# A change to a kernel

A Trainium2 kernel in raw Bass. Each change is traced through the code before it is run; then its result is given, and at the end why.

## The inputs

The reference program's inputs, by name, type and shape:

~~~text
x: float32 [4, 512, 512]
ctx_2048: float32 [4, 512, 512]
mask_BxS2_bk0: bool [4, 512]
L0_attn_q_w: float32 [512, 512]
L0_attn_q_b: float32 [512]
L0_attn_kv_w: float32 [1024, 512]
L0_attn_kv_b: float32 [1024]
L0_attn_o_w: float32 [512, 512]
L0_xattn_gamma: float32 []
L0_ffn_w_gate: float32 [2048, 512]
L0_ffn_w_up: float32 [2048, 512]
L0_ffn_w_down: float32 [512, 2048]
L1_attn_Wqkv: float32 [512, 1536]
L1_attn_bqkv: float32 [1536]
L1_attn_Wo: float32 [512, 512]
L1_attn_bo: float32 [512]
L1_ffn_gate_up_packed: int32 [2816, 64]
L1_ffn_gate_up_scales: float16 [4, 2816]
L1_ffn_down_packed: int32 [512, 176]
L1_ffn_down_scales: float16 [11, 512]
~~~

## The kernel

This version passes the check below. Parts that the changes do not touch are left out, as marked.

~~~python
from contextlib import ExitStack
import concourse.bass as bass
import numpy as np
from concourse import mybir
F32 = mybir.dt.float32
F32R = mybir.dt.float32r
BF16 = mybir.dt.bfloat16
F16 = mybir.dt.float16
I32 = mybir.dt.int32
U32 = mybir.dt.uint32
U8 = mybir.dt.uint8
U16 = mybir.dt.uint16
# ... lines 13 to 15 left out
P = 128
B, S, D = 4, 512, 512
NT = S // P
NF = D // P
# ... lines 20 to 26 left out
    def sbuf(self, name, shape, dt=F32, side="left"):
        return self.tiles.enter_context(self.nc.sbuf_tensor(f"{self.stage}_{name}", shape, dt, side=side))
# ... lines 29 to 31 left out
class Past:
    def __init__(self, norm, names, sems):
        self.norm, self.names, self.sems = norm, names, sems
    def over(self, eng):
        eng.wait_ge(self.norm.summed, B * NT)
# ... lines 37 to 47 left out
def transpose_tiles(pe, bank, source, ident, tiles=4):
    for k in range(tiles):
        last = pe.transpose(bank[:, k * P:(k + 1) * P], source[:, k, :], ident)
    return last
def split_matmuls(pe, bank, lhs, rhs, tiles, before=None):
# ... lines 53 to 56 left out
        last = pe.matmul(bank, lhs(a, k), rhs(c, k), start=n == 0, stop=n == len(steps) - 1)
# ... lines 58 to 75 left out
class Norm:
    def __init__(self, m, X, tiles):
        self.X, self.stats, self.mean_var = X, tiles.stats, tiles.mean_var
        self.var, self.rstd, self.power = tiles.var, tiles.rstd, tiles.power
        self.power_set, self.summed, self.measured, self.averaged, self.var_ready, self.rstd_ready, self.normed = (
            m.sem(n) for n in ("power_set", "summed", "measured", "averaged", "var_ready", "rstd_ready", "normed"))
    def constants(self, dve):
        dve.memset(self.power[:], -0.5).then_inc(self.power_set, 1)
    def statistics(self, dve, b, t):
        wait_apart(dve, self.power_set, (self.summed, b * NT + t + 1))
# ... lines 86 to 96 left out
    def root(self, pool, b):
        pool.wait_ge(self.var_ready, b + 1)
        pool.tensor_tensor(self.rstd[:], self.var[:], self.power[:], ALU.pow).then_inc(self.rstd_ready, 1)
class TileNorm:
    def __init__(self, m, X, tiles):
        self.X, self.stats, self.mean_var = X, tiles.stats, tiles.mean_var
        self.var, self.rstd, self.power = tiles.var, tiles.rstd, tiles.power
        self.power_set, self.summed, self.measured, self.averaged, self.var_ready, self.rstd_ready, self.normed = (
            m.sem(n) for n in ("power_set", "summed", "measured", "averaged", "var_ready", "rstd_ready", "normed"))
# ... lines 106 to 110 left out
    def statistics(self, dve, b, t):
# ... lines 112 to 114 left out
        wait_apart(dve, self.power_set, (self.summed, b * NT + t + 1))
# ... lines 116 to 118 left out
    def root(self, pool, b, t):
        if not there(b, t):
            return
        i = t % NT
        wait_tile(pool, self.averaged, b, t)
        pool.tensor_scalar(self.var[:, i:i + 1], self.mean_var[:, i, 1:2], LN_EPS, None, ALU.add).then_inc(self.var_ready, 1)
        wait_tile(pool, self.var_ready, b, t)
        pool.tensor_tensor(self.rstd[:, i:i + 1], self.var[:, i:i + 1], self.power[:, 0:1], ALU.pow).then_inc(self.rstd_ready, 1)
# ... lines 127 to 149 left out
def rope_attention(nc, block, names, pairs, x_in, xT_in, qk_wT, v_w, o_wT, qk_bias, qk_bias_turned, v_bias, cos, sin, X, norm_tiles, banks, ident):
    NQ = 2 * NF
    with ExitStack() as ctx:
        m = Memory(nc, ctx, names, "rope")
        wT = m.sbuf("wT", [P, 2, NF, 2, D], F32R)
        xt = m.sbuf("xt", [P, NF, S])
# ... lines 156 to 160 left out
        cosT = m.sbuf("cosT", [P, 2, S])
        sinT = m.sbuf("sinT", [P, 2, S])
        xT = m.sbuf("xT", [P, 2, NF, S], F32R)
        rot = m.sbuf("rot", [P, 2, 2, S])
        qk = m.sbuf("qk", [P, 2, S])
        qkT = m.sbuf("qkT", [P, 2, NQ, S], F32R)
        v = m.sbuf("v", [P, 2, NT, D], F32R)
        probs = m.sbuf("probs", [P, NT, S])
        pT = m.sbuf("pT", [P, 2, NT, S], F32R)
# ... lines 170 to 172 left out
        norm = Norm(m, X, norm_tiles)
# ... lines 174 to 201 left out
        out_ready, inverted = m.sem("out_ready"), m.sem("inverted")
        def freed(kind, b, i):
            return {"qk": (qk_rotated, b * NQ + i + 1), "fold": (fold_low, i + 1), "bias": (bias_kept, 1),
                    "v": (v_biased, b * NT + i + 1), "scores": (probs_ready, b * NT + i + 1),
                    "out": (norm.summed, b * NT + i + 1)}[kind]
# ... lines 207 to 244 left out
        def _(pool):
# ... lines 246 to 256 left out
            for b in range(B):
                for o in range(NQ):
# ... lines 259 to 261 left out
                    if b and o == 5:
                        norm.root(pool, b - 1)
# ... lines 264 to 321 left out
        def _(dve):
# ... lines 323 to 332 left out
            def rotate(b, o):
# ... lines 334 to 339 left out
                for half in range(2):
                    to = slice(64 * half, 64 * half + 64)
                    at = slice(64 - 64 * half, 128 - 64 * half)
# ... lines 343 to 353 left out
            for b in range(B):
# ... lines 355 to 394 left out
                for t in range(NT):
                    dve.wait_ge(out_ready, b * NT + t + 1)
                    dve.scalar_tensor_tensor(out=X[:, b, t, :], in0=bank("out", b, t)[:], scalar=inverse[:, t:t + 1],
                                             in1=X[:, b, t, :], op0=ALU.mult, op1=ALU.add).then_inc(norm.summed, 1)
        @block.tensor
        def _(pe):
# ... lines 401 to 443 left out
            for b in range(B):
# ... lines 445 to 463 left out
                for t in range(NT):
                    pe.wait_ge(p_low, b * NT + t + 1)
                    split_matmuls(pe, take("out", b, t), lambda a, k: pT[:, a, t, k * P:(k + 1) * P],
                                  lambda a, k: v[:, a, k], NT).then_inc(out_ready, 1)
        return Past(norm, names, m.sems)
class TernaryWeights:
# ... lines 470 to 473 left out
    def __init__(self, nc, ctx, names):
# ... lines 475 to 483 left out
        self.ones_set, self.summed, self.totals, self.spread, self.measured, self.rated, self.clipped, self.kept = (
            m.sem(n) for n in ("ones_set", "summed", "totals", "spread", "measured", "rated", "clipped", "kept"))
# ... lines 486 to 494 left out
    def sum(self, act, n, half, junk=None):
# ... lines 496 to 498 left out
        act.wait_ge(self.summed, 2 * n + half)
        act.activation(junk, self.chunks[n][:, half * 1024:half * 1024 + 1024], ACT.Abs,
                       accum_out=self.sums[:, w, 2 * c + half:2 * c + half + 1]).then_inc(self.summed, 1)
    def total(self, dve, of, n):
        dve.wait_ge(self.summed, 8 * of.stop)
        dve.tensor_reduce(self.sums2[:, of], self.sums[:, of], AX, ALU.add).then_inc(self.totals, 1)
    def means(self, dve, of, bank, n):
        dve.wait_ge(self.spread, n)
# ... lines 507 to 535 left out
class HeadPairs:
# ... lines 537 to 550 left out
    def load(self, sp, g):
        b, pair = divmod(g, NT)
        for half in range(2):
            for h in range(2):
                to, at = slice(64 * half, 64 * half + 64), slice(64 * h, 64 * h + 64)
# ... lines 556 to 576 left out
def head_attention(nc, block, names, past, pairs, start, ctxT_in, gamma_in, w_ternary, weights, X, norm_tiles, banks, ident):
# ... lines 578 to 589 left out
    with ExitStack() as ctx:
# ... lines 591 to 593 left out
        cT = m.sbuf("cT", [P, 2, NF, S])
# ... lines 595 to 599 left out
        spread = m.sbuf("spread", [P, 2, D])
# ... lines 601 to 604 left out
        norm = TileNorm(m, X, norm_tiles)
# ... lines 606 to 609 left out
        inverted, o_ready, spread_ready, spread_kept, scaled = (
            m.sem(n) for n in ("inverted", "o_ready", "spread_ready", "spread_kept", "scaled"))
# ... lines 612 to 646 left out
        def _(pool):
# ... lines 648 to 650 left out
            def add(g):
                b, pair = divmod(g, NT)
                pool.wait_ge(scaled, g + 1)
                pool.tensor_tensor(X[:, b, pair, :], part[:, g % 2], X[:, b, pair, :], ALU.add).then_inc(norm.summed, 1)
            for g in range(PAIRS + 1):
# ... lines 656 to 658 left out
                if g == 0:
                    past.norm.root(pool, B - 1)
# ... lines 661 to 664 left out
                norm.root(pool, 0, g - 2)
        @block.scalar
        def _(act):
            past.over(act)
            for n in range(ALL + TILES + 1):
# ... lines 670 to 683 left out
                if k == 0 and g >= 2:
# ... lines 685 to 688 left out
                    act.activation(spread[:, j % 2], banks[7][:], ACT.Copy).then_inc(spread_kept, 1)
# ... lines 690 to 698 left out
        def _(dve):
            past.over(dve)
            norm.constants(dve)
            for n in range((PAIRS + 1) * TILES + 2):
# ... lines 703 to 727 left out
                if k == 1 and 2 <= g <= PAIRS + 1:
                    j = g - 2
                    dve.wait_ge(o_ready, j + 1)
                    dve.wait_ge(spread_kept, j + 1)
                    if j >= 2:
                        dve.wait_ge(norm.summed, j - 1)
                    dve.tensor_tensor(part[:, j % 2], banks[5 + j % 2][:], spread[:, j % 2], ALU.mult).then_inc(scaled, 1)
# ... lines 735 to 752 left out
        def _(pe):
            for n in range(ALL + TILES):
# ... lines 755 to 765 left out
                if g == MEANS and k == 3:
                    pe.wait_ge(weights.ones_set, 1)
                    pe.wait_ge(weights.totals, 1)
                    pe.wait_ge(spread_kept, g - 1)
                    pe.matmul(banks[7][:, 0:2], weights.ones[:], weights.sums2[:, 0:2], start=True,
                              stop=True).then_inc(weights.spread, 1)
# ... lines 772 to 780 left out
                if g >= 1 and k in (4, 6):
# ... lines 782 to 794 left out
                    if f0 == 2:
# ... lines 796 to 798 left out
                        if j >= 1:
                            pe.wait_ge(spread_kept, j)
# ... lines 801 to 818 left out
        self.weights, self.hadamard, self.X, self.banks, self.ident = weights, hadamard, X, banks, ident
# ... lines 820 to 853 left out
    def turn_q(self, pe, t, bank=None):
# ... lines 855 to 860 left out
    def keep_q(self, act, t, bank=None):
# ... lines 862 to 864 left out
class CausalStart:
# ... lines 866 to 871 left out
    def __init__(self, nc, names, begin, top, gpsimd_copies, wqkv, qk_bias, X, banks, ident):
        m = self.m = Memory(nc, None, names, "causal_start")
        self.nc, self.begin, self.end, self.top, self.bottom = nc, begin, begin, top, top
        self.wqkv, self.qk_bias, self.X, self.banks, self.ident = wqkv, qk_bias, X, banks, ident
# ... lines 876 to 878 left out
        self.xT = self.right("xT", [P, 2, NF, S])
        self.qk = self.left("qk", [P, 2, 2, S], F32R)
# ... lines 881 to 888 left out
        self.qS, self.kS = self.left("qS", [P, 2, GH, S], F32R), self.left("kS", [P, 2, GH, S], F32R)
# ... lines 890 to 982 left out
def ternary_ffn(nc, block, names, past, start, then, w_ternary, weights, X, norm_tiles, banks, ident):
# ... lines 984 to 990 left out
    with ExitStack() as ctx:
# ... lines 992 to 1006 left out
        norm = TileNorm(m, X, norm_tiles)
# ... lines 1008 to 1061 left out
        def _(pool):
            past.over(pool)
            for t in range(TILES):
# ... lines 1065 to 1070 left out
                if t == 0:
                    past.norm.root(pool, 0, TILES - 1)
                if t == 4:
                    past.clear(pool, norm.var_ready)
                norm.root(pool, 0, t - 3)
# ... lines 1076 to 1082 left out
            for t in (LAST - 2, LAST - 1):
                norm.root(pool, 0, t)
        @block.scalar
        def _(act):
            past.over(act)
            SUM_AT = ((0, 0), (0, 1), (0, 2), (0, 3), (1, 0), (1, 1), (1, 2), (1, 3))
            def silus(t, c):
# ... lines 1090 to 1095 left out
                if (t, c) in SUM_AT:
                    n, half = divmod(SUM_AT.index((t, c)), 2)
                    weights.sum(act, 8 + n, half, y[:, 0:1024])
# ... lines 1099 to 1184 left out
        def _(dve):
# ... lines 1186 to 1228 left out
            def add_down(t):
# ... lines 1230 to 1233 left out
                dve.scalar_tensor_tensor(out=x, in0=banks[4][:], scalar=down_step[:, t % NT:t % NT + 1], in1=x,
                                         op0=ALU.mult, op1=ALU.add).then_inc(norm.summed, 1)
# ... lines 1236 to 1328 left out
        def _(pe):
# ... lines 1330 to 1378 left out
            def down(t):
# ... lines 1380 to 1383 left out
                else:
                    pe.wait_ge(norm.summed, t)
# ... lines 1386 to 1392 left out
            def step(t):
                gate_up(t, 0)
                if t == 2:
                    pe.wait_ge(weights.totals, 2)
                    pe.matmul(banks[4][:, 0:1], weights.ones[:], weights.sums2[:, 2:3], start=True,
                              stop=True).then_inc(weights.spread, 1)
# ... lines 1399 to 1416 left out
                down(t - 3)
            pe.wait_ge(start.had_loaded, 16)
            for t in range(-1, TILES):
                step(t)
            turn_y(LAST - 2)
            turn_z(LAST - 1)
            down(LAST - 2)
            products(LAST - 1)
            turn_z(LAST)
            then.project(pe, 0)
            products(LAST)
            turn_y(LAST - 1)
            then.project(pe, 1)
            down(LAST - 1)
            turn_y(LAST)
            down(LAST)
        return Past(norm, names, m.sems)
def causal_attention(nc, block, names, past, first, start, v_bias, wo, bo_row, later, own_head, X, norm_tiles, banks, ident):
    DH, GH = first.DH, first.GH
    GROUPS = B * NF
    STEPS = 11
    MASKED = first.MASKED
    TILE = (3, 3, 3, 3, 2, 2, 2, 2, 1, 1, 0)
    FIRST = (0, 1, 2, 3, 0, 1, 2, 3, 0, 2, 0)
    HEADS = (1, 1, 1, 1, 1, 1, 1, 1, 2, 2, 4)
    UNITS = ((3, 0), (3, 1), (3, 2), (3, 3), (2, 0), (2, 1), (2, 2), (1, 0), (1, 1), (0, 0))
    NU = len(UNITS) + 1
    ROW = (0, 4, 7, 9)
    TURN = (5, 6, 7, 8, 9, 10, 11, 12, 13, 14, 15)
    BY_ACT = (1, 3, 4, 5, 7, 8, 9)
# ... lines 1447 to 1453 stand in the diff
    LATER = (NT - 1) * GH
    with ExitStack() as ctx:
        m = Memory(nc, ctx, names, "causal")
        first.room(m)
        wH, wL, xT, qS, kS = first.wH, first.wL, first.xT, first.qS, first.kS
        mask, lowest, neg, total, weight = first.mask, first.lowest, first.neg, first.total, first.weight
        count, extra, inverse, v_column, wT = first.count, first.extra, first.inverse, first.v_column, first.weightT
        step_in = first.step_in
        w_o = m.sbuf("w_o", [P, NF, D])
        o_bias = m.sbuf("o_bias", [P, D])
        v = m.sbuf("v", [P, NT, D])
        probs = m.sbuf("probs", [P, GH * 9 * P])
        pT = m.sbuf("pT", [P, 10, GH, P])
# ... lines 1467 to 1473 stand in the diff
        at_tile = (None, 7 * GH * P, 4 * GH * P, 0)
        def probs_of(i):
            if i == 0:
                return probs_of(2)[:, :, 0:P]
            return probs[:, at_tile[i]:at_tile[i] + (i + 1) * GH * P].rearrange("p (h s) -> p h s", h=GH)
        wo_loaded, consts, counts, bias_ready, bias_kept, biased = (
            m.sem(n) for n in ("wo_loaded", "consts", "counts", "bias_ready", "bias_kept", "biased"))
        x_turned, x_high, x_low, qk_ready, qk_low = first.x_turned, first.x_high, first.x_low, first.qk_ready, first.qk_low
        v_ready, v_kept, sums_ready, tails_kept = (m.sem(n) for n in ("v_ready", "v_kept", "sums_ready", "tails_kept"))
        (q_stacked, k_stacked) = first.stacked
        scores_ready, masked, tops_ready, neg_ready, probs_ready, p_turned, kept_by_act, kept_by_dve = (
            m.sem(n) for n in ("scores_ready", "masked", "tops_ready", "neg_ready", "probs_ready", "p_turned",
                               "kept_by_act", "kept_by_dve"))
        weights_ready, counted, wholed, inverted, spread_ready, spread_kept = (
            m.sem(n) for n in ("weights_ready", "counted", "wholed", "inverted", "spread_ready", "spread_kept"))
        values_done, o_ready, o_scaled, out_ready = (m.sem(n) for n in ("values_done", "o_ready", "o_scaled", "out_ready"))
        later_tiles = slice(0, LATER)
        padded = weight[:, 0:(NT - 1) * LATER].rearrange("p (i c) -> p i c", c=LATER)
        own_columns = weight[:].rearrange("p (i c) -> p i c", c=LATER + GH)[:, :, 0:GH]
        def by_tile(columns):
            return columns.rearrange("p (i h) -> p i h", h=GH)
        def late(G):
            return 0
        def bank_of(G, j):
            return banks[7 if j and G % NF in (1, 0) else 6]
        def exps_done(n):
            G, k = divmod(n, STEPS)
            return G * NT * GH + sum(HEADS[:k + 1])
        def unit_kept(n):
            G, u = divmod(n, NU)
# ... lines 1504 to 1519 left out
        def _(sp):
# ... lines 1521 to 1523 left out
            sp.dma_start(w_o[:], rows(wo)).then_inc(wo_loaded, 16)
# ... lines 1525 to 1527 left out
            for G in range(1, GROUPS):
                stack(sp, G, 0, 0)
                stack(sp, G, 1, 0)
                if G == NF + 5:
                    past.clear(sp, norm.var_ready)
            sp.wait_ge(qk_ready, 2 * GROUPS)
            start.load(sp)
        @block.gpsimd
        def _(pool):
            past.over(pool)
            past.norm.root(pool, 0, B * NT - 1)
            for i in range(NT):
                pool.memset(count[:, i * GH:(i + 1) * GH], float(P * (NT - 1 - i))).then_inc(counts, 1)
            pool.memset(weight[:], 0.0).then_inc(counts, 1)
            for n in (4, 5, 6, 7):
                first.kv_lows(pool, n)
            stack(pool, 1, 0, 1)
            first.kv_lows(pool, 9)
            stack(pool, 1, 1, 1)
            first.kv_lows(pool, 11)
            for G in range(1, GROUPS + 1):
                b, g = divmod(G, NF)
                if G % NF in (2, 0):
                    past_b = (G - 1) // NF
                    if G == 2:
                        pool.wait_ge(past.norm.normed, B * NT)
                        pool.wait_ge(bias_kept, 1)
                    pool.wait_ge(x_turned, (past_b + 1) * NF)
                    pool.wait_ge(scores_ready, (G - 1) * STEPS + 1)
                    for t in (0, 1) if G % NF else (2, 3):
                        pool.tensor_tensor(X[:, past_b, t, :], X[:, past_b, t, :], o_bias[:], ALU.add).then_inc(biased, 1)
# ... lines 1559 to 1566 stand in the diff
            def x_highs(b, f, bank):
                act.wait_ge(x_turned, b * NF + f + 1)
                act.activation(xT[:, 0, f], banks[bank][:], ACT.Copy).then_inc(x_high, 1)
            def keep(G, u):
                act.wait_ge(p_turned, G * NU + u + 1)
                act.wait_ge(values_done, G)
                i, j = UNITS[u]
                act.activation(pT[:, ROW[j] + i - j].rearrange("p h t -> p (h t)"), banks[3 + (G * NU + u) % 2][:],
                               ACT.Copy).then_inc(kept_by_act, 1)
            def keep_v(b, t):
                act.wait_ge(v_ready, b * NT + t + 1)
                act.wait_ge(values_done, b * NF)
                act.activation(v[:, t], banks[6 + t % 2][:], ACT.Copy).then_inc(v_kept, 1)
            def exps(n):
                G = n // STEPS
                view, i, h, heads, columns = tile(n)
                act.wait_ge(neg_ready, n + 1)
                if i == 0:
                    act.wait_ge(p_turned, G * NU + 5)
                elif G:
                    act.wait_ge(p_turned, (G - 1) * NU + (None, 9, 10, 4)[i])
                for one in range(heads):
                    at = columns.start + one
                    act.activation(probs_of(i)[:, h + one], view[:, one], ACT.Exp, bias=neg[:, G % 2, at:at + 1],
                                   accum_out=total[:, G % 2, at:at + 1]).then_inc(probs_ready, 1)
            def own_weights(G):
                act.wait_ge(*((counted, G) if G else (counts, NT + 1)))
                act.activation(own_columns, by_tile(neg[:, G % 2, later_tiles]), ACT.Exp,
                               bias=lowest[:, 0:1]).then_inc(weights_ready, 1)
            def keep_spread(G):
                act.wait_ge(spread_ready, G + 1)
                if G >= 1:
                    act.wait_ge(o_scaled, G)
                act.activation(spread[:], banks[7][:], ACT.Copy).then_inc(spread_kept, 1)
# ... lines 1601 to 1623 left out
        def _(dve):
# ... lines 1625 to 1645 left out
                dve.wait_ge(masked, n + 1)
                if i == NT - 1:
                    dve.tensor_reduce(neg[:, G % 2, columns], view, AX, ALU.max, negate=True).then_inc(neg_ready, 1)
                else:
                    dve.tensor_reduce(neg[:, G % 2, columns], view, AX, ALU.max, negate=True).then_inc(tops_ready, 1)
                    dve.wait_ge(tops_ready, G * (STEPS - GH) + k - GH + 1)
                    dve.tensor_scalar(neg[:, G % 2, columns], neg[:, G % 2, columns], -MASKED, None,
                                      ALU.min).then_inc(neg_ready, 1)
            def invert(G):
                if G == 0:
                    dve.wait_ge(counts, NT + 1)
                dve.wait_ge(weights_ready, G + 1)
                dve.tensor_tensor(by_tile(extra[:, later_tiles]), own_columns, by_tile(count[:, later_tiles]),
                                  ALU.mult).then_inc(counted, 1)
                dve.wait_ge(counted, G + 1)
                dve.wait_ge(probs_ready, (G + 1) * NT * GH)
                old = total[:, G % 2]
                dve.tensor_tensor(old[:, later_tiles], old[:, later_tiles], extra[:, later_tiles],
                                  ALU.add).then_inc(wholed, 1)
                dve.wait_ge(wholed, G + 1)
                if G >= 1:
                    dve.wait_ge(spread_ready, G)
                dve.reciprocal(inverse[:], old).then_inc(inverted, 1)
            def keep_bias():
                dve.wait_ge(bias_ready, 1)
                dve.tensor_tensor(o_bias[:], banks[5][:], bo, ALU.add).then_inc(bias_kept, 1)
            def keep_weights(G):
                dve.wait_ge(p_turned, (G + 1) * NU)
                dve.wait_ge(o_ready, G)
                dve.tensor_copy(wT[0:LATER], banks[3 + ((G + 1) * NU - 1) % 2][0:LATER, 0:(NT - 1) * P]).then_inc(kept_by_dve, 1)
# ... lines 1676 to 1684 stand in the diff
                dve.tensor_tensor(tails, banks[5][0:LATER], own, ALU.mult).then_inc(tails_kept, 1)
            def add_output(b, t):
                dve.wait_ge(biased, (b + 1) * NT)
                dve.wait_ge(out_ready, b * NT + t + 1)
                dve.tensor_tensor(X[:, b, t, :], banks[OUT[t][1]][:], X[:, b, t, :], ALU.add).then_inc(norm.summed, 1)
            for n in range(GROUPS * STEPS + 11):
                G, k = divmod(n, STEPS)
                b, g = divmod(G, NF)
                for u in (u for u in range(1, NU - 1) if u not in BY_ACT):
                    if (k - TURN[u] - 1) % STEPS == 0 and 0 <= (n - TURN[u] - 1) // STEPS < GROUPS:
                        keep((n - TURN[u] - 1) // STEPS, u)
                if G < GROUPS:
                    tops(n)
                    if k == TURN[0] + 1:
                        keep(G, 0)
# ... lines 1700 to 1706 stand in the diff
                if n == 0:
                    past.norm.statistics(dve, 0, B * NT - 1)
                if n in (1, 2, 3):
                    past.norm.scale(dve, 0, B * NT - 4 + n)
                if n == 7:
                    keep_bias()
                if g == 1 and k == SUMS + 1 and G < GROUPS:
                    keep_tails(b)
                for f in range(NF):
                    if b + 1 < B and n - b * NF * STEPS == 2 * STEPS + TURN_X[f][0] + 1:
                        x_lows(b + 1, f, TURN_X[f][1])
                if G >= 1:
                    if k == TURN[NU - 1] + 1 - STEPS:
                        keep_weights(G - 1)
                    if k == SPREAD + 2:
                        scale_output(G - 1)
                if G >= 1 and k == INVERT:
# ... lines 1724 to 1734 stand in the diff
            for t in range(NT):
                dve.wait_ge(out_ready, (B - 1) * NT + t + 1)
                dve.tensor_tensor(X[:, B - 1, t, :], banks[6 + t % 2][:], X[:, B - 1, t, :], ALU.add).then_inc(norm.summed, 1)
        @block.tensor
        def _(pe):
            w = (wH, wL)
            def turn_x(b, f, bank):
                if b == 1 and f == 0:
                    pe.wait_ge(past.norm.normed, B * NT)
# ... lines 1744 to 1749 stand in the diff
            def project(G, j, n):
                at = slice(j * D + G % NF * P, j * D + (G % NF + 1) * P)
                a, c = PASSES[n]
                if n == 0:
                    if G < NF:
                        first.wait_split(pe, j, G)
                    pe.wait_ge(x_high, (G // NF + 1) * NF)
                    pe.wait_ge(x_low, G // NF * NF + 3)
                    if bank_of(G, j) is banks[7]:
                        pe.wait_ge(spread_kept, max(G - 2, 0))
                    elif j and bank_of(G, 0) is banks[6]:
                        pe.wait_ge(qk_low, 2 * G + j)
                    else:
                        pe.wait_ge(qk_low, 2 * G)
                    if G % NF == 2 and j == 0:
                        pe.wait_ge(v_kept, G // NF * NT + 3)
                if n == 1:
                    pe.wait_ge(x_low, (G // NF + 1) * NF)
                for k in range(NF):
                    last = pe.matmul(bank_of(G, j)[:], w[a][:, k, at], xT[:, c, k], start=n == 0 and k == 0, stop=n == 2 and k == NF - 1)
                if n == 2:
                    last.then_inc(qk_ready, 1)
            def project_v(b, t):
                if b == 0:
                    first.wait_split(pe, 2, NF - 1)
                if t % 2:
                    pe.wait_ge(spread_kept, b * NF)
                else:
                    pe.wait_ge(qk_low, 2 * (b * NF + 2))
                if t >= 2:
                    pe.wait_ge(v_kept, b * NT + t - 1)
                split_matmuls(pe, banks[6 + t % 2][:], lambda a, k: xT[:, a, k, t * P:(t + 1) * P],
                              lambda a, k: w[a][:, k, 2 * D:3 * D], NF).then_inc(v_ready, 1)
            def sum_values(b):
                pe.wait_ge(v_kept, (b + 1) * NT)
                if b == 0:
# ... lines 1786 to 1792 stand in the diff
            def score(n):
                G, k = divmod(n, STEPS)
                view, i, h, heads, _ = tile(n)
                if k == 0:
                    for copies in q_stacked + k_stacked:
                        pe.wait_ge(copies, COPIES * (G + 1))
                if n >= 3:
                    pe.wait_ge(probs_ready, exps_done(n - 3))
                for one in range(heads):
                    last = pe.matmul(view[:, one], qS[0:3 * DH, G % 2, h + one, i * P:(i + 1) * P],
                                     kS[0:3 * DH, G % 2, h + one, 0:(i + 1) * P], start=True, stop=True)
                last.then_inc(scores_ready, 1)
            def turn(G, u):
                n = G * NU + u
                i, j = UNITS[u]
                pe.wait_ge(probs_ready, G * NT * GH + GH * (NT - i))
                if n >= 2:
                    pe.wait_ge(*unit_kept(n - 2))
                for h in range(GH):
                    last = pe.transpose(banks[3 + n % 2][:, h * P:(h + 1) * P], probs_of(i)[:, h, j * P:(j + 1) * P], ident)
                last.then_inc(p_turned, 1)
            def turn_weights(G):
                n = G * NU + NU - 1
                pe.wait_ge(weights_ready, G + 1)
                pe.wait_ge(*unit_kept(n - 2))
                for i in range(NT - 1):
                    last = pe.transpose(banks[3 + n % 2][0:LATER, i * P:(i + 1) * P], padded[:, i], ident)
                last.then_inc(p_turned, 1)
            def values(G):
                b, g = divmod(G, NF)
                pe.wait_ge(*unit_kept(G * NU + 8))
                pe.wait_ge(*unit_kept(G * NU + 9))
# ... lines 1825 to 1830 stand in the diff
                                  pT[:, ROW[j]:ROW[j] + NT - j, h], start=j == 0, stop=False, skip_group_check=True)
                last.then_inc(values_done, 1)
            def tail(G):
                g = G % NF
                pe.wait_ge(*unit_kept(G * NU + NU - 1))
                pe.matmul(banks[5][:, 0:(NT - 1) * P], tails[:, g * P:(g + 1) * P], wT[0:LATER], start=False, stop=True,
                          skip_group_check=True).then_inc(o_ready, 1)
            def spread_inverse(G):
# ... lines 1839 to 1846 stand in the diff
                    for h in range(GH):
# ... lines 1848 to 1865 stand in the diff
                for k in range(NF):
                    last = pe.matmul(banks[5][:], v_column[:, k:k + 1].to_broadcast([P, P]), w_o[:, k], start=k == 0, stop=k == NF - 1)
                last.then_inc(bias_ready, 1)
            score(0)
            past.over(pe)
            for n in range(GROUPS * STEPS + 9):
                G, k = divmod(n, STEPS)
                b, g = divmod(G, NF)
                if n + 1 < GROUPS * STEPS:
                    score(n + 1)
                for u in range(NU - 1):
                    if (k - TURN[u]) % STEPS == 0 and 0 <= (n - TURN[u]) // STEPS < GROUPS:
                        turn((n - TURN[u]) // STEPS, u)
                if G >= 1:
                    if k == TURN[NU - 1] - STEPS:
                        turn_weights(G - 1)
                    if k == VALUES:
                        values(G - 1)
                    if k == TAIL:
                        tail(G - 1)
                    if k == SPREAD:
                        spread_inverse(G - 1)
                if G + 1 < GROUPS:
                    for j in range(2):
                        for third in range(3):
                            if k == PROJECT[j][third] + late(G + 1):
                                project(G + 1, j, third)
                if n == 6:
                    fold_bias()
                if G < GROUPS:
# ... lines 1896 to 1903 stand in the diff
                        if b + 1 < B and n - b * NF * STEPS == 2 * STEPS + TURN_X[f][0]:
                            turn_x(b + 1, f, TURN_X[f][1])
# ... lines 1906 to 1912 stand in the diff
class Fp4Weights:
    UNPACK = 2.0 ** 14
    NG = 4
    ROOM = 3
    def __init__(self, nc, ctx, names):
        GW = 2 * P
        m = self.m = Memory(nc, ctx, names, "fp4_weights")
        self.values = m.sbuf("values", [P, self.NG, NI, GW], F32R)
        self.raw = m.sbuf("raw", [P, self.NG, self.ROOM, GW], U16)
        self.bits = m.sbuf("bits", [P, 2, self.NG, GW], U16)
        self.size = m.sbuf("size", [P, self.NG, GW], U16)
        self.shift = m.sbuf("shift", [P, 1], I32)
        self.scales16 = m.sbuf("scales16", [P, self.NG * NI * 2], F16)
        self.scales = m.sbuf("scales", [P, self.NG, NI, 2])
        self.x_sorted = m.sbuf("x_sorted", [P, NT, D])
        self.loaded = [m.sem(f"loaded_{slot}") for slot in range(self.ROOM)]
        self.scales_loaded, self.scaled, self.shifts_set, self.fields, self.packed, self.unpacked, self.sorted_x = (
            m.sem(n) for n in ("scales_loaded", "scaled", "shifts_set", "fields", "packed", "unpacked", "sorted_x"))
    def load(self, sp, i, gu_packed):
        words = gu_packed.rearrange("(g j) i c -> j g i c", g=self.NG)
        if i >= self.ROOM:
            sp.wait_ge(self.packed, i - self.ROOM + 1)
        for nibble in range(4):
            sp.dma_start(self.raw[32 * nibble:32 * nibble + 32, :, i % self.ROOM],
                         words[:, :, i]).then_inc(self.loaded[i % self.ROOM], 16)
    def load_scales(self, sp, gu_scales):
        sp.dma_start(self.scales16[:], gu_scales).then_inc(self.scales_loaded, 16)
    def constants(self, dve):
        for nibble in range(4):
            dve.memset(self.shift[32 * nibble:32 * nibble + 32], 12 - 4 * nibble).then_inc(self.shifts_set, 1)
# ... lines 1943 to 1964 left out
class MemoryStart:
    def __init__(self, nc, names, ctx_in, ctxT_in, mask_in, X, banks, ident):
        m = self.m = Memory(nc, None, names, "start")
        self.ctx_in, self.ctxT_in, self.mask_in, self.X, self.banks, self.ident = ctx_in, ctxT_in, mask_in, X, banks, ident
        self.nc, self.end = nc, nc.sbuf_top
        self.raw_turned, self.raw = self.place("raw_turned", [P, NF, S], F32), self.place("raw", [P, NT, D], F32)
        self.keys, self.values = self.place("keys0", [P, 2, NF, S], F32R), self.place("values0", [P, 2, NT, D], F32R)
        self.xT = self.place("xT", [P, 2, 2, NF, P], F32R)
        self.drop = self.place("drop", [P, 2, S], F32)
        self.mask = self.place("mask", [P, S], U8)
# ... lines 1975 to 1989 left out
    def load_mask(self, sp, b):
        sp.dma_start(self.mask[:], self.mask_in[b].to_broadcast([P, S])).then_inc(self.mask_loaded, 16)
# ... lines 1992 to 2009 left out
def memory_attention(nc, block, names, past, start, weights, then, fp4_in, X, norm_tiles, banks, ident):
# ... lines 2011 to 2019 left out
    with ExitStack() as stack:
# ... lines 2021 to 2023 left out
        keys = (start.keys, m.sbuf("keys1", [P, 2, NF, S], F32R))
# ... lines 2025 to 2027 left out
        scores = m.sbuf("scores", [P, 2, S])
        probs = m.sbuf("probs", [P, 2, S])
# ... lines 2030 to 2036 left out
        norm = TileNorm(m, X, norm_tiles)
# ... lines 2038 to 2089 left out
        def _(pool):
# ... lines 2091 to 2107 left out
            for s in range(TILES + 1):
# ... lines 2109 to 2111 left out
                if s == 4:
                    past.norm.root(pool, B - 1)
                norm.root(pool, 0, s - 2)
# ... lines 2115 to 2175 left out
        def _(dve):
# ... lines 2177 to 2207 left out
            def add(s):
# ... lines 2209 to 2212 left out
                dve.scalar_tensor_tensor(out=x, in0=banks[6 + s % 2][:], scalar=factor[:, i:i + 1], in1=x,
                                         op0=ALU.mult, op1=ALU.add).then_inc(norm.summed, 1)
# ... lines 2215 to 2245 left out
        def _(pe):
# ... lines 2247 to 2266 left out
            def value(s):
# ... lines 2268 to 2270 left out
                if s >= 2:
                    pe.wait_ge(norm.summed, s - 1)
# ... lines 2273 to 2298 left out
class Fp4Start:
    NG = 4
    def __init__(self, nc, names, weights, d_packed, d_scales, banks, ident):
        m = self.m = Memory(nc, None, names, "fp4_start")
        self.nc, self.end = nc, nc.sbuf_top
        self.weights, self.d_packed, self.d_scales, self.banks, self.ident = weights, d_packed, d_scales, banks, ident
# ... lines 2305 to 2308 left out
        self.xT = self.place("xT", [P, 2, self.NG, S], F32R, 32 * D)
# ... lines 2310 to 2330 left out
def fp4_ffn(nc, block, names, past, start, weights, out, X, norm_tiles, banks, ident):
# ... lines 2332 to 2334 left out
    STEPS = B * NI
    SLOTS = 3
    PAST_STATISTICS, PAST_SCALE = NI + 1, (NI + 6, NI + 7)
    ENDS = [(b, range(NT)) for b in range(B - 1)] + [(B - 1, range(0, 2)), (B - 1, range(2, NT))]
    with ExitStack() as stack:
# ... lines 2340 to 2343 left out
        gate = m.sbuf("gate", [P, 2, 2, S])
        up = m.sbuf("up", [P, 2, S])
        hT = m.sbuf("hT", [P, SLOTS, 2, S], F32R)
        squares = m.sbuf("squares", [P, S], BF16)
# ... lines 2348 to 2352 left out
        norm = Norm(m, X, norm_tiles)
# ... lines 2354 to 2370 left out
        def scale(n, g, half):
            return scales[:, g, n % NI, half:half + 1]
# ... lines 2373 to 2376 left out
        def _(sp):
            for b in range(B):
                if b == 2:
                    past.clear(sp, norm.var_ready, 3)
                for t in range(NT):
                    if b + 1 < B:
                        sp.wait_ge(norm.normed, b * NT + t + 1)
                    elif t % 2 == 0:
# ... lines 2385 to 2390 left out
        def _(pool):
            past.over(pool)
            def low(n):
                pool.wait_ge(h_high, n + 1)
                pool.tensor_tensor(hT[:, n % SLOTS, 1], up[:, n % 2], hT[:, n % SLOTS, 0].bitcast(F32),
# ... lines 2396 to 2400 left out
            def root(k):
                pool.wait_ge(norm.var_ready, k + 1)
                at = columns(ENDS[k])
                pool.tensor_tensor(norm.rstd[:, at], norm.var[:, at], norm.power[:, at], ALU.pow).then_inc(norm.rstd_ready, 1)
# ... lines 2405 to 2408 left out
            for n in range(STEPS):
# ... lines 2410 to 2416 left out
                if b and i == 5:
                    root(b - 1)
                if n == PAST_STATISTICS + 1:
                    past.norm.root(pool, 0, B * NT - 1)
# ... lines 2421 to 2434 left out
            for k in (B - 1, B):
                at, done = columns(ENDS[k]), ENDS[k][1].stop
                pool.wait_ge(norm.summed, (B - 1) * NT + done)
# ... lines 2438 to 2441 left out
                root(k)
# ... lines 2443 to 2446 left out
        def _(act):
# ... lines 2448 to 2461 left out
            def high(n):
                act.wait_ge(h_ready, n + 1)
                if n >= SLOTS:
                    act.wait_ge(down_ready, NT * (n - SLOTS + 1))
                act.activation(hT[:, n % SLOTS, 0], up[:, n % 2], ACT.Copy).then_inc(h_high, 1)
# ... lines 2467 to 2508 left out
            for t in range(NT):
                act.wait_ge(norm.summed, (B - 1) * NT + t + 1)
# ... lines 2511 to 2521 left out
        def _(dve):
# ... lines 2523 to 2568 left out
            def add(k):
                b, tiles = ENDS[k]
                dve.wait_ge(rooted, k + 1)
                for t in tiles:
                    dve.scalar_tensor_tensor(out=X[:, b, t, :], in0=banks[t][:], scalar=inverse[:, t:t + 1],
                                             in1=X[:, b, t, :], op0=ALU.mult, op1=ALU.add,
                                             accum_out=sums[:, t:t + 1] if b == B - 1 else None).then_inc(norm.summed, 1)
# ... lines 2576 to 2633 left out
        def _(pe):
# ... lines 2635 to 2643 left out
            def sums(n, g, half, ready):
                if n < NI:
                    pe.wait_ge(weights.unpacked, n + 1)
                of = slice(half * P, half * P + P)
# ... lines 2648 to 2650 left out
            def gate_up(n, half):
                b, i = divmod(n, NI)
                for g in range(NG):
                    if half:
                        pe.wait_ge(*((gate_odd, 2 * n + g // 2 + 1) if g % 2 else (gate_even, 2 * n + g // 2 + 1)))
                    elif i:
# ... lines 2657 to 2662 left out
                    sums(n, g, half, (gate_ready, up_ready)[half])
            def down(n, tiles):
# ... lines 2665 to 2669 left out
                for t in tiles:
                    if i == 0 and b:
                        pe.wait_ge(norm.summed, (b - 1) * NT + t + 1)
                    for k, (a, c) in enumerate(PASSES):
                        last = pe.matmul(banks[t][:], hT[:, n % SLOTS, a, t * P:(t + 1) * P], wd[:, c, i],
                                         start=i == 0 and k == 0, stop=i == NI - 1 and k == 2)
                    last.then_inc(down_ready, 1)
            for n in range(STEPS):
# ... lines 2678 to 2683 left out
                elif i == 2:
                    gate_up(n, 0)
                    gate_up(n, 1)
                elif i == 3:
# ... lines 2688 to 2708 left out
        banks = [ctx.enter_context(nc.psum_tensor(f"bank{n}", [P, 512], F32)) for n in range(8)]
# ... lines 2710 to 2766 left out
def rope_tables():
    half = P // 2
    inv_freq = (np.float32(1.0) / np.float32(10000.0) ** (np.arange(half, dtype=np.float32) / np.float32(half)))
    angles = np.arange(S, dtype=np.float32)[None, :] * inv_freq.astype(np.float32)[:, None]
# ... lines 2771 to 2784 left out
def lay_out(a):
    cos, sin = (np.stack([t * np.float32(P ** -0.5), t], axis=1) for t in rope_tables())
    later, own_head = causal_tables()
    ca = np.ascontiguousarray
    qk_bias = np.concatenate([a["L0_attn_q_b"], a["L0_attn_kv_b"][:D]]).reshape(2 * NF, P)
    order = hidden_order()
    gu_order = np.stack([order, order + GU], axis=1).reshape(-1)
    gu_halfwords = ca(a["L1_ffn_gate_up_packed"]).view(np.uint16)[gu_order]
    d_halfwords = ca(a["L1_ffn_down_packed"]).view(np.uint16).T
    d_rows = [np.arange(P), P + np.arange(P)] + [
        np.concatenate([2 * P + np.arange(96), 2 * P + 32 * j + np.arange(32)]) for j in range(3)]
    d_groups = np.stack([r[::32] // 32 for r in d_rows])
    return {
        "gu_packed": ca(gu_halfwords.T).reshape(P, NI, 2 * P),
        "gu_scales": ca(a["L1_ffn_gate_up_scales"][:, gu_order].reshape(4, NI, 2, P).transpose(3, 0, 1, 2)).reshape(P, 8 * NI),
        "d_packed": ca(d_halfwords[np.stack(d_rows)].transpose(1, 0, 2)),
        "d_scales": ca(a["L1_ffn_down_scales"][d_groups].transpose(1, 0, 2))[:, None],
        "x": ca(a["x"]), "xT": ca(a["x"].transpose(0, 2, 1)),
        "ctx": ca(a["ctx_2048"]), "ctxT": ca(a["ctx_2048"].transpose(0, 2, 1)),
        "gamma": ca(a["L0_xattn_gamma"]).reshape(1, 1),
        "w_gate": ca(a["L0_ffn_w_gate"].T), "w_up": ca(a["L0_ffn_w_up"].T), "w_down": ca(a["L0_ffn_w_down"].T),
        "hadamard": hadamard(P),
        "wqkv": ca(a["L1_attn_Wqkv"]), "causal_bias": ca(a["L1_attn_bqkv"][:2 * D].reshape(2 * NF, P).T),
        "causal_v_bias": ca(a["L1_attn_bqkv"][2 * D:].reshape(NF, P).T), "wo": ca(a["L1_attn_Wo"]),
        "bo": ca(a["L1_attn_bo"][None]), "later": later, "own_head": own_head,
        "mask": ca(a["mask_BxS2_bk0"])[:, None],
        "q_wT": ca(a["L0_attn_q_w"].T), "k_wT": ca(a["L0_attn_kv_w"][:D].T), "v_w": ca(a["L0_attn_kv_w"][D:]), "o_wT": ca(a["L0_attn_o_w"].T),
        "qk_bias": ca(qk_bias.T), "qk_bias_turned": ca(np.roll(qk_bias, P // 2, axis=1).T),
        "v_bias": ca(a["L0_attn_kv_b"][D:].reshape(NF, P).T), "cos": ca(cos), "sin": ca(sin),
    }
def kernel(**inputs):
# ... lines 2816 to 2822 stand in the diff
    decoder_kernel(nc, ins, out)
    result = run_bass_kernel_spmd(nc, [{f"in_{name}": a for name, a in arrays.items()}], core_ids=[0])
    return result.results[0]["out"]
~~~

## The check

Each version is built for the chip and then run in the instruction-level simulator with its race detector on. The run must end, and the outputs must be finite and agree with the reference within bounds. A version can fail by a data race, a semaphore race, a deadlock, NaN or inf, wrong values, a read of memory that it has not written, or a refusal by the build. The simulator fills memory that was never written with NaN and refuses most reads of bytes that still belong to an earlier tile.

## Change 1, to the kernel above

~~~diff
--- before.py
+++ after.py
@@ -1447,7 +1447,8 @@
     VALUES, TAIL, SPREAD, INVERT = 5, 6, 7, 2
     PROJECT = ((0, 0, 1), (3, 3, 4))
     VALUE = (8, 9, 10, 11)
-    OUT = ((10, 5), (12, 5), (13, 7), (15, 7))
+    OUT = ((10, 5), (20, 7), (23, 5), (33, 5))
+    SLOTS = NF + 2
     SUMS = 3
     TURN_X = ((5, 7), (6, 6), (8, 6), (9, 7))
     COPIES = 16 * 3 * GH // 2
@@ -1467,7 +1468,7 @@
         tails_own = m.sbuf("tails_own", [64, D])
         tails, own = tails_own[0:LATER], tails_own[32:32 + LATER]
         spread = m.sbuf("spread", [P, S])
-        oT = m.sbuf("oT", [P, NF, S])
+        oT = m.sbuf("oT", [P, SLOTS, S])
         norm = Norm(m, X, norm_tiles)
         flat = pT[:].rearrange("p r h t -> p (r h t)")
         bo = spread[:]
@@ -1559,8 +1560,8 @@
                 if 1 < G < GROUPS:
                     stack(pool, G, 0, 1)
                     stack(pool, G, 1, 1)
-                if b and g == 2:
-                    norm.root(pool, b - 1)
+                if b >= 2 and g == 0:
+                    norm.root(pool, b - 2)
         @block.scalar
         def _(act):
             past.over(act)
@@ -1676,9 +1677,9 @@
             def scale_output(G):
                 dve.wait_ge(spread_kept, G + 1)
                 dve.wait_ge(o_ready, G + 1)
-                if G >= NF and G % NF == 0:
-                    dve.wait_ge(out_ready, G // NF * NT)
-                dve.tensor_tensor(oT[:, G % NF], banks[5][:], spread[:], ALU.mult).then_inc(o_scaled, 1)
+                if G >= SLOTS:
+                    dve.wait_ge(out_ready, ((G - SLOTS) // NF + 1) * NT)
+                dve.tensor_tensor(oT[:, G % SLOTS], banks[5][:], spread[:], ALU.mult).then_inc(o_scaled, 1)
             def keep_tails(b):
                 dve.wait_ge(sums_ready, b + 1)
                 dve.wait_ge(o_ready, b * NF)
@@ -1700,7 +1701,7 @@
                 if G + 1 < GROUPS and k - late(G + 1) in (PROJECT[0][-1] + 1, PROJECT[1][-1] + 1):
                     first.low(dve, G + 1, (PROJECT[0][-1] + 1, PROJECT[1][-1] + 1).index(k - late(G + 1)), bank_of(G + 1, (PROJECT[0][-1] + 1, PROJECT[1][-1] + 1).index(k - late(G + 1))))
                 for t in range(NT):
-                    if 1 <= b < B and n - b * NF * STEPS == OUT[t][0] + 1:
+                    if 1 <= b < B and n - b * NF * STEPS == OUT[t][0] + 2:
                         add_output(b - 1, t)
                 if n in (4, 6):
                     first.q_lows(dve, n + 4)
@@ -1724,11 +1725,11 @@
                     invert(G - 1)
                 if 1 <= b < B:
                     for t in range(NT):
-                        if n - b * NF * STEPS == OUT[t][0] + 1:
+                        if n - b * NF * STEPS == OUT[t][0] + 2:
                             norm.statistics(dve, b - 1, t)
                             if t == NT - 1:
                                 norm.variance(dve, b - 1)
-                    if g == 1 and 7 <= k <= 10:
+                    if g == 3 and 7 <= k <= 10:
                         norm.scale(dve, b - 1, (k - 7,))
             start.x_lows(dve, 0)
             dve.wait_ge(biased, B * NT)
@@ -1744,6 +1745,8 @@
                 pe.wait_ge(qk_low, 2 * (b * NF))
                 if bank == 7:
                     pe.wait_ge(spread_kept, b * NF - (3 if f == 0 else 2))
+                    if b >= 2:
+                        pe.wait_ge(norm.summed, (b - 2) * NT + 2)
                 elif f > 1:
                     pe.wait_ge(x_low, b * NF + f)
                 transpose_tiles(pe, banks[bank], X[:, b][:, :, f * P:(f + 1) * P], ident).then_inc(x_turned, 1)
@@ -1786,7 +1789,7 @@
                     pe.wait_ge(bias_kept, 1)
                 pe.wait_ge(o_scaled, b * NF)
                 if b:
-                    pe.wait_ge(norm.summed, (b - 1) * NT + 2)
+                    pe.wait_ge(norm.summed, (b - 1) * NT + 1)
                 for j in range(NT - 1):
                     last = pe.matmul(banks[5][0:LATER], step_in[:, j], v[:, j + 1], start=j == 0, stop=j == NT - 2)
                 last.then_inc(sums_ready, 1)
@@ -1825,6 +1828,8 @@
                 pe.wait_ge(v_kept, (b + 1) * NT)
                 pe.wait_ge(o_scaled, G)
                 pe.wait_ge(tails_kept, b + 1)
+                if b and 1 <= g < NF - 1:
+                    pe.wait_ge(norm.summed, (b - 1) * NT + g + 2)
                 for j in range(NT):
                     for h in range(GH):
                         last = pe.matmul(banks[5][DH * h:DH * h + DH, j * P:], v[:, j, g * P + DH * h:g * P + DH * h + DH],
@@ -1839,8 +1844,8 @@
                 pe.wait_ge(inverted, G + 1)
                 pe.wait_ge(spread_kept, G)
                 pe.wait_ge(qk_low, min(2 * (G + 3), 2 * GROUPS))
-                if G % NF == 0 and G:
-                    pe.wait_ge(norm.summed, G // NF * NT)
+                if G % NF == 1 and G > NF:
+                    pe.wait_ge(norm.summed, (G // NF - 1) * NT + 2)
                 if G % NF == 1 and G // NF + 1 < B:
                     pe.wait_ge(x_low, (G // NF + 1) * NF + 1)
                 for i in range(NT):
@@ -1848,18 +1853,17 @@
                         one = inverse[:, i * GH + h:i * GH + h + 1].to_broadcast([P, DH])
                         last = pe.matmul(banks[7][DH * h:DH * h + DH, i * P:(i + 1) * P], one, ident, start=True, stop=True)
                 last.then_inc(spread_ready, 1)
-            def output(b, t, bank):
-                pe.wait_ge(o_scaled, (b + 1) * NF)
-                if b + 1 < B:
-                    if t == 2:
-                        pe.wait_ge(v_kept, (b + 2) * NT)
-                    elif t:
-                        pe.wait_ge(norm.summed, b * NT + t)
-                elif t >= 2:
-                    pe.wait_ge(norm.summed, b * NT + t - 1)
-                for k in range(NF):
-                    last = pe.matmul(banks[bank][:], oT[:, k, t * P:(t + 1) * P], w_o[:, k], start=k == 0, stop=k == NF - 1)
-                last.then_inc(out_ready, 1)
+            def output(b, t, bank, half):
+                if half == 0:
+                    pe.wait_ge(o_scaled, (b + 1) * NF + (0, 0, 1, 2)[t] * (b + 1 < B))
+                    if b + 1 == B and t >= 2:
+                        pe.wait_ge(norm.summed, b * NT + t - 1)
+                    if b + 1 < B and t == 1:
+                        pe.wait_ge(spread_kept, (b + 1) * NF + 1)
+                for k in (2 * half, 2 * half + 1):
+                    last = pe.matmul(banks[bank][:], oT[:, (b * NF + k) % SLOTS, t * P:(t + 1) * P], w_o[:, k], start=k == 0, stop=k == NF - 1)
+                if half:
+                    last.then_inc(out_ready, 1)
             def fold_bias():
                 pe.wait_ge(wo_loaded, 16)
                 pe.wait_ge(consts, 16 * 4)
@@ -1896,8 +1900,8 @@
                     for t in range(NT):
                         if n - b * NF * STEPS == VALUE[t]:
                             project_v(b, t)
-                        if b and n - b * NF * STEPS == OUT[t][0]:
-                            output(b - 1, t, OUT[t][1])
+                        if b and n - b * NF * STEPS - OUT[t][0] in (0, 1):
+                            output(b - 1, t, OUT[t][1], n - b * NF * STEPS - OUT[t][0])
                     if g == 1 and k == SUMS:
                         sum_values(b)
                     for f in range(NF):
@@ -1906,7 +1910,8 @@
             pe.wait_ge(norm.normed, NT)
             start.turn_x(pe, 0)
             for t in range(NT):
-                output(B - 1, t, 6 + t % 2)
+                output(B - 1, t, 6 + t % 2, 0)
+                output(B - 1, t, 6 + t % 2, 1)
         return Past(norm, names, m.sems + first.m.sems)
 GU = 1408
 NI = GU // P
@@ -2816,7 +2821,7 @@
     from concourse.bacc import Bacc
     from concourse.bass_utils import run_bass_kernel_spmd
     arrays = lay_out({name: np.asarray(value) for name, value in inputs.items()})
-    nc = Bacc("TRN2", target_bir_lowering=False, num_devices=1)
+    nc = Bacc("TRN2", target_bir_lowering=False, num_devices=1, dynamic_dma_scratch_size=8192)
     ins = {name: nc.dram_tensor(f"in_{name}", a.shape, mybir.dt.from_np(a.dtype), kind="ExternalInput").ap()
            for name, a in arrays.items()}
     out = nc.dram_tensor("out", (B, S, D), F32, kind="ExternalOutput").ap()
~~~

### Trace

1. Hunks in order.
   - OUT becomes (10, bank 5), (20, bank 7), (23, bank 5), (33, bank 5); SLOTS = 6.
   - `oT` grows from 4 to 6 slots of [P, 512] fp32.
   - Pool: `norm.root(pool, b - 2)` at g == 0, b >= 2, in place of `root(b - 1)` at g == 2.
   - `scale_output`: slot G % 6, new `out_ready` wait.
   - `add_output` and `statistics` move to OUT + 2; `norm.scale` moves from g == 1 to g == 3.
   - PE waits on `norm.summed` change in `turn_x`, `sum_values`, `values`, `spread_inverse`.
   - `output` splits into two halves with new waits; the `v_kept` wait and most `summed` waits leave.
   - `dynamic_dma_scratch_size=8192`.

2. Bank 5 in block b, with n' = n - 44b. PE: `values`/`tail` at n' = 5/6 (group 4b-1), 16/17 (4b), 27/28 (4b+1), 38/39 (4b+2); `sum_values` at 14; output tiles 0, 2, 3 at 10-11, 23-24, 33-34. DVE reads: `scale_output` at 9, 20, 31, 42; `keep_tails` at 15; adds at 12, 25, 35. Each writer against the reader before it:
   - Output 0 waits `o_scaled` 4b, the scaling of 4b-1.
   - `sum_values` waits `summed` (b-1)*4+1, the add of tile 0.
   - `values(4b)` waits `tails_kept` b+1.
   - Output 2 waits `o_scaled` 4b+1, the read at 20.
   - `values(4b+1)`, g = 1, waits `summed` (b-1)*4+3, tiles 0 to 2.
   - Output 3 waits `o_scaled` 4b+2, the read at 31.
   - `values(4b+2)`, g = 2, waits `summed` 4b, all four.
   - `values(4b+3)` waits `o_scaled` 4b+3, the read at 42.
   
   No writer of bank 5 is left without its wait.

3. Bank 7. Output 1 runs at 20-21. The previous user is `spread_inverse(4b)` at 18, read by ACT's `keep_spread`. Output 1 waits `spread_kept` (b-1+1)*4+1 = 4b+1, that very copy. After it come `turn_x` f = 0 at 27 (22 + 5), then `spread_inverse(4b+1)` at 29. `turn_x(b+1, 0)` waits `summed` (b-1)*4+2, the add of tile 1 at DVE 22. In block 3 there is no `turn_x`, but `spread_inverse(13)` waits (3-1)*4+2 = 10, which is tile 1 of batch 2. Projections into bank 7 fall at n' 3-4 and 36-37, away from 20-22. Bank 7 is covered.

4. A removed wait: output 2 held PE for `v_kept` (b+2)*NT, and `spread_inverse(4b)` held for `summed`. `project_v` t = 3 writes bank 7 at n' = 11 and ACT reads it. Can `spread_inverse(4b)` at 18 overwrite it early? PE has executed `sum_values(b)` at 14 in between, whose `pe.wait_ge(v_kept, (b + 1) * NT)` precedes it on the same queue. The copy of tile 3 is finished. `qk_low` 2*(G+3) remains for the projected groups. Closed.

5. Split accumulation. Half 0 has start at k = 0, half 1 has stop at k = 3. Between the halves PE runs other work. The Trainium skill says a first matmul clears written bits over its whole 2 KiB bank. At n' 10-11 the others are `project_v` (banks 6 and 7), scores and transposes (banks 3 and 4 are quoted). At 20-21 and 23-24 no bank 7 or bank 5 matmul lies between the halves: `values`, `tail`, `spread` need k = 5, 6, 7, while these are k = 9, 10 and k = 1, 2. At 33-34, k = 0, 1, again none. Projections at g = 2 (n' 22-26, for G+1 = 4b+3) use bank 6. The score views are left out, but this hunk does not move them. The final loop issues both halves back to back. The increment sits on the last matmul, and the same page gives matmuls program-order completion, so one increment covers both halves.

6. `oT` slots. Batch b' reads slots (4b'+k) % 6, k 0 to 3, matching the writer's G % 6. Group G overwrites G-6 and waits `out_ready` ((G-6)//4+1)*4. G = 6: wait 4, batch 0. G = 9: group 3, wait 4. G = 10: group 4, wait 8. G = 15: group 9, batch 2, wait 12. Each is the full count of the batch owning the overwritten slot. Reads: half 0 waits at least (b'+1)*4 scalings, all four groups. The last batch uses slots 0, 1, 2, 3 for groups 12 to 15, with `o_scaled` 16. Data is consistent.

7. Could that wait hang? `scale_output(6)` runs at n = 77+9 = 86; batch 0's last half is at PE n = 44+34 = 78. `scale_output(10)` at 130 against 122; `scale_output(14)` at 174 against 166. PE at those points waits on DVE events at 75, 119, 163 (`scale_output` of the second group), all earlier than the blocked position. No cycle.

8. Other new PE waits against DVE position: `sum_values` at 14 needs the add at 12; `turn_x` and `values` at 27 need adds at 22 and 25; `values` at 38 needs the add at 35. Each add needs `out_ready` one or more iterations before. `score(n+1)` waits for exps of n-2, which need DVE's `tops(n-2)`, again earlier. No ring.

9. Norm chain. Variance of batch 0 comes at DVE n = 44+35 = 79. Pool at G = 8 passes `scores_ready` 78 (score 77), adds bias, issues `stack(pool, 8, ...)`, then `root(0)`. DVE's `norm.scale(0)` starts at n = 84. Does stacking group 8 need DVE beyond 84? The lows of group 8 are made at k = 2 and k = 5 of G = 7, n = 79 and 82, before 84. The body of `stack` is left out; by the printed producers it can proceed. G = 12 gives `root(1)`, and `range(1, GROUPS + 1)` reaches G = 16 with b = 4, g = 0, `root(2)`, against variance at 167 and scale at 172. Batch 3 is left to `past.norm.root(pool, B - 1)` in the next part. All four roots exist.

10. Reuse of the shared statistics tiles: `scale(b-1)` ends at n' = 43; the next batch's statistics begin at n' = 12 of the following block, each behind its wait for `summed`, raised by an add that DVE issues after those scalings. Variance for b comes after `scale(b-1)`, and `rstd` was produced before it. `past.clear(sp, norm.var_ready)` sits at G = 9 and its event at 79 precedes group 9's stacking. At the end, `pe.wait_ge(norm.normed, NT)` is met by batch 0's scaling at n = 84-87.

11. `add_output` needs `biased` 4b. Pool's G = 4b iteration does the bias before `root(b - 2)`, so the later root does not hold it back. X of batch b-1 is touched by DVE only after that count.

12. Space: `oT` gains 2*512*4 = 4096 bytes per partition; the SBUF page puts the descriptor carveout at 16 KiB, and a setting of 8192 would give back 8 KiB. The total cannot be formed, since placement lines are left out. The risk is the Pool queue's descriptor ring: the Trainium skill's hang page lists overflow of that carveout. The visible count is `COPIES = 16 * 3 * GH // 2`, a few copies per stack; their shapes and the builder's accounting are unprinted, so no failure follows.

13. Weighing: no printed access is unordered, and no wait points forward. The riskiest new access is output 1 in bank 7 followed by `turn_x` and `spread_inverse(4b+1)`; `pe.wait_ge(norm.summed, (b - 2) * NT + 2)` and its twin in `spread_inverse` close it. What remains is space and the halved scratch, unseen. The forecast is a pass.

Verdict before the run: it passes the check (chance of passing: 77 in 100).

### Result

The version passed the check. It also gave the right result on a Trainium2 chip.

## Why change 1 passed

A near version failed with a data race:

~~~text
PsumBankConflict: PSUM bank conflict (core 0): PE WRITE(bank5) and the earlier DVE READ(bank5) both use PSUM bank 5, partitions 0-31, and nothing orders them: the earlier instruction is DVE instruction #1203 and engine PE is only synchronized with DVE instructions through #1202.
Prior Instruction I-12355 : DVE TensorTensor wait:S[causal_out_ready]>=3 out=[dt.float32@X_set+1024:[[8192, 128], [1, 512]]] in=[dt.float32@bank5_set:[[512, 128], [1, 512]], dt.float32@X_set+1024:[[8192, 128], [1, 512]]] op=AluOpType.add  update:S[causal_summed]++1
[cut]
~~~

From that version to this one:

~~~diff
--- before.py
+++ after.py
@@ -1829,6 +1829,6 @@
                 pe.wait_ge(o_scaled, G)
                 pe.wait_ge(tails_kept, b + 1)
-                if g and b:
-                    pe.wait_ge(norm.summed, (b - 1) * NT + (1, 3, 4)[g - 1] if g < 3 else b * NT)
+                if b and 1 <= g < NF - 1:
+                    pe.wait_ge(norm.summed, (b - 1) * NT + g + 2)
                 for j in range(NT):
                     for h in range(GH):
~~~

The easiest place to break is bank 5. Tile 2 of the previous batch is now written there at n' = 23-24. DVE adds it at n' = 25, and `values(4b+1)` overwrites the bank at n' = 27. The line that orders the last two is `pe.wait_ge(norm.summed, (b - 1) * NT + g + 2)`. For b = 1, g = 1 it waits for 3, and `summed` reaches 3 only when tile 2's add completes.

In the near version the same wait at g = 1 was for `(b - 1) * NT + 1`, which is 1, tile 0's add. Its message names the unprotected read: a DVE add with `wait:S[causal_out_ready]>=3` on `X_set+1024`, which is batch 0, tile 2. The PE write is not named, but it is `values(5)`: `tail(5)` follows a score that needs `tops(26)`, later on DVE than the add, and output 3 waits for the scaling at n' = 31. PE being synchronized only through #1202 fits. `score(28)` of that block, earlier on PE's queue, needs the exps of step 25, hence DVE's `tops(25)`. That reduce stands just before the add in the DVE loop and is likely #1202.

The rule comes from the message: two engines on one PSUM bank and the same partitions must be ordered. The Trainium skill's PSUM page says the same per bank and quadrant. This version was right on a chip; the near version there is not run.

The trace in hindsight. The forecast was right. Step 2 decided it: "`values(4b+1)`, g = 1, waits `summed` (b-1)*4+3, tiles 0 to 2" is exactly what the near version lacked.

Loose: step 1, "most `summed` waits leave", for `output`: one of its two `summed` lines leaves, which is six of the eight waits executed, and the last-batch wait stays. False by omission: step 5, "At n' 10-11 the others are `project_v`...": `project(4b+2, 0, ...)` also runs at n' = 11, into bank 6, so its conclusion stands.

Step 13 ranked bank 7 as riskiest, while the run that failed did so on bank 5, already closed in step 2.

Step 12's doubt about space and the halved scratch is settled for this version by the build and the chip run. Step 9's `stack` and step 10's `past.clear` rested on left-out bodies.

To carry over. When output tiles are moved to later steps in a shared PSUM bank, recount for each later writer of that bank which tile's read its wait value covers. Here g = 1 needed the third add, and a wait for the first left one DVE instruction unordered.
